# Group norm, self-similarity descriptors, 1x1 convolution residual, then per-plane pooled mixing

A Trainium2 kernel in raw Bass, and a series of changes to it. Each change is traced through the code, then its result is given.

Each image is held in `arena` as four channel tiles of 4096 pixels, with two images alternating by parity, and is processed in eight chunks of 512 pixels. The scalar engine normalises a chunk into `g32` and `gh`, the vector engine adds the low part `gl`, and the tensor engine forms Gram blocks, descriptors and the convolution in PSUM. The gpsimd engine splits the normalised descriptors into `fh` and `fl`, and the sync queue regroups them into `tpair`, from which `tail` adds the descriptor term to the convolution. `conv_out` and `residual` finish each chunk, the planes are stored to DRAM, and a second phase sorts the planes into classes and mixes each plane with its pooled copies. Counted semaphores, with image and chunk numbers in many of the waits, order the engines.

## The inputs

The reference program's inputs, by name, type and shape:

~~~text
x: float32 [16, 512, 64, 64]
L0_conv_W: float32 [512, 537]
L0_conv_bias: float32 [512]
L1_conv_w1: float32 [32, 512]
L1_conv_b1: float32 [32]
L1_conv_w2: float32 [512, 32]
L1_conv_b2: float32 [512]
~~~

## The kernel

This version passes the check below. Parts that the changes do not touch are left out, as marked.

~~~python
import numpy as np
from contextlib import ExitStack
import concourse.bass as bass
from concourse import mybir
P = 128
C, H, W = 512, 64, 64
PIX = H * W
CT = C // P
ROWS = 8
CH = H // ROWS
CW = ROWS * W
NB = H // 2
PAIRS = ROWS // 2
PRING = 2 * PAIRS
AFTER, SAME, BEFORE = range(3)
KS = 5
D = KS * KS
CG = 16
HID = 32
NCLS = 6
SC = 64.0
EPS = 1e-5
EPS_D = 1e-6
RING = 4
LOWEST = -3.4028234663852886e38
PADC = 6
REC = 4
MAGIC = 1.5 * 2.0 ** 23
BUFS = 4
REP = 3 * 32
QUADS = 4
QW = CW // QUADS
def const_arrays():
    p = np.arange(P)
    k, r, j = p // 16, p // 8 % 2, p % 8
    w = 8 * j + k
    band = (np.abs(w[:, None] - w[None, :]) <= KS // 2).astype(np.float32)
    pick = np.zeros((P, 3, 2, QUADS, 32), np.float32)
    for role in range(3):
        for e in range(2):
            for t in range(QUADS):
                di = r + 2 * (1 - role) - e
                rho = (k - 2 * t + 2) % 8
                ok = (np.abs(di) <= KS // 2) & (rho < 6)
                pick[p[ok], role, e, t, (rho * KS + di + 2)[ok]] = 1.0
    ssum = (p[:, None] // 32 == p[None, :] // 32).astype(np.float32) * 2.0 ** -12
    gavg = (p[:, None] // CG == p[None, :] // CG).astype(np.float32) / CG
    ident = np.eye(P, dtype=np.float32)
    before = (p[:, None] < p[None, :]).astype(np.float32)
    ones = np.ones((P, P), np.float32)
    return np.concatenate([band, pick.reshape(P, -1), ssum, gavg, ident, before, ones], axis=1)
CONST_W = P + 3 * 2 * QUADS * 32 + P + 4 * P
def turned_rows():
    rows = np.full((D * KS,), C, np.int64)
    for par in range(2):
        for rho in range(6):
            for di in range(KS):
                if 0 <= rho - par < KS:
                    rows[(rho * KS + di) * 2 + par] = C + di * KS + rho - par
    return rows.reshape(D, KS)
def build(nc, x, wt, wturn, bias, w1t, b1, w2t, b2, consts, out):
    fp32, fp16, i32 = mybir.dt.float32, mybir.dt.float16, mybir.dt.int32
    ALU, ACT, AX = mybir.AluOpType, mybir.ActivationFunctionType, mybir.AxisListType
    B = x.shape[0]
    NC = B * CT
    NPL = NC * P
    NT = -(-(NC + NCLS - 1) // BUFS) * BUFS
    COLS = min(8, NC // 2)
    assert B >= 4 and NC % (2 * COLS) == 0
    nc.disable_value_cache = True
    x_v = x.rearrange("b (t p) h w -> b p t (h w)", p=P)
    wturn_v = wturn.rearrange("a (b n) -> (a b) n", n=C)[0:64, :].rearrange("(m q) n -> m (q n)", q=2)
    out_rows = out.rearrange("b c h w -> (b c) (h w)")
    y_dram = nc.dram_tensor("y_planes", [NPL, PIX], fp32, kind="Internal").ap()
    y_v = y_dram.rearrange("(b t p) n -> b p t n", t=CT, p=P)
    no_out = nc.dram_tensor("no_out", [NT, REC], fp32, kind="Internal").ap()
    rec_dram = nc.dram_tensor("plane_records", [NPL, REC], fp32, kind="Internal").ap()
    ctx = ExitStack()
    with ctx:
        def sem(name):
            return ctx.enter_context(nc.semaphore(name))
        def sb(name, shape, dt):
            return ctx.enter_context(nc.sbuf_tensor(name, shape, dt))
        cst = sb("cst", [P, CONST_W], fp32)
        o = 0
        band = cst[:, o:o + P]; o += P
        pick = cst[:, o:o + 6 * QUADS * 32].rearrange("p (r e t m) -> p r e t m", r=3, e=2, t=QUADS)
        o += 6 * QUADS * 32
        ssum = cst[:, o:o + P]; o += P
        gavg = cst[:, o:o + P]; o += P
        ident = cst[:, o:o + P]; o += P
        before = cst[:, o:o + P]; o += P
        ones = cst[:, o:o + P]; o += P
        bias_sb = sb("bias_sb", [P, CT], fp32)
        epsd = sb("epsd", [P, 1], fp32)
        epsg = sb("epsg", [P, 1], fp32)
# ... lines 97 to 106 left out
        ARENA = 50944
        arena = sb("arena", [P, ARENA], fp32)
        pos = [0]
        def take(n):
            pos[0] += n
            assert pos[0] <= ARENA
            return arena[:, pos[0] - n:pos[0]]
# ... lines 114 to 129 left out
        stage_d = arena[:, CT * PIX + CT * C:CT * PIX + (CT + 2) * C]
        def xs_quarter(par, q):
            return arena[:, bass.ds(par * (CT * PIX), CT * PIX)]\
                .rearrange("p (t n) -> p t n", t=CT)[:, :, q * (PIX // 4):(q + 1) * (PIX // 4)]
# ... lines 134 to 163 left out
        WP = W + 2 * PADC
# ... lines 165 to 179 left out
        psum = ctx.enter_context(nc.psum_tensor("psum", [P, 8, 512], fp32))
# ... lines 181 to 240 left out
        GROUPED = 3 * QUADS * 16
        STATS_CHAIN = 7
        STATS_AT = 4
        def xs(ct, lo, n, par):
            return arena[:, bass.ds(par * (CT * PIX) + (ct * PIX + lo), n)]
        def turned(a):
            return a.rearrange("p (u r j k) -> p u k r j", r=2, j=8, k=8)
        def classed(a):
            return a.rearrange("p (u k r j) -> p u k r j", k=8, r=2, j=8)
        def gram_parts(t):
            parts, row = [], 2 * t
            while row < min(2 * t + 4, H):
                end = min(2 * t + 4, H, (row // (RING * ROWS) + 1) * RING * ROWS)
                parts.append(((row - 2 * t) * W, (row % (RING * ROWS)) * W, (end - row) * W))
                row = end
            return parts
        @block.sync
        def _(sp):
            sp.dma_start(cst[:, :], consts[:, :]).then_inc(s_const, 16)
            sp.dma_start(bias_sb[:, :], bias.rearrange("(t p) -> p t", p=P),
                         allow_slow_non_contiguous=True).then_inc(s_const, 16)
            for q in range(4):
                sp.dma_start(xs_quarter(0, q), x_v[0, :, :, q * 1024:(q + 1) * 1024]).then_inc(x_loaded[q], 16)
                if q == 0:
                    sp.dma_start(stage_w, wt[0:C, :].rearrange("(t p) n -> p t n", p=P)).then_inc(s_const, 16)
                if q == 1:
                    for rep in range(3):
                        sp.dma_start(stage_d[32 * rep:32 * rep + 32, :], wturn_v).then_inc(s_wd_in, 16)
            sp.wait_ge(s_wsplit, 6)
            sp.wait_ge(s_vchain, 1)
            for q in range(4):
                sp.dma_start(xs_quarter(1, q), x_v[1, :, :, q * 1024:(q + 1) * 1024]).then_inc(x_loaded[q], 16)
            def regroup(i, c):
                n, half = i * CH + c, c % 2
                sp.wait_ge(s_th, n + 1)
                if not (isinstance(i, int) and i == 0 and c < 2):
                    sp.wait_ge(s_conv, (n - 1) * CT)
                for rep, src in ((0, fh), (1, fh), (2, fl)):
                    if rep == 2:
                        sp.wait_ge(s_t, n + 1)
                    for t in range(QUADS):
                        sp.dma_start(tpair[32 * rep:32 * rep + 32, half, t * QW:(t + 1) * QW],
                                     src[32 * t:32 * t + 32, half, :]).then_inc(grouped[half], 16)
            def store(i, q):
                sp.wait_ge(s_y, i * (CH * CT) + (q + 1) * 2 * CT)
                sp.dma_start(y_v[bass.ds(i, 1), :, :, q * 1024:(q + 1) * 1024].rearrange("b p t n -> p (b t) n"),
                             xs_quarter(i % 2, q)).then_inc(y_stored[q], 16)
            def load(i, q):
                sp.wait_ge(y_stored[q], (i + 1) * 16)
                sp.dma_start(xs_quarter(i % 2, q),
                             x_v[bass.ds(i + 2, 1), :, :, q * 1024:(q + 1) * 1024].rearrange("b p t n -> p (b t) n"))\
                  .then_inc(x_loaded[q], 16)
            def image(i, prev=True, load_prev=True, load_own=True):
                for c in range(CH):
                    regroup(i, c)
                    if c == 0 and prev:
                        store(i - 1, 3)
                    if c % 2 == 0 and c:
                        store(i, c // 2 - 1)
                    if c < 2 and load_prev:
                        load(i - 1, 2 + c)
                    if c in (4, 6) and load_own:
                        load(i, c // 2 - 2)
                    if c == 2 and not (load_prev or load_own):
                        second_layer_weights()
            def second_layer_weights():
                for q in range(4):
                    sp.wait_ge(y_stored[q], 16 * (B - 1))
                sp.dma_start(w1_sb, w1t.rearrange("(t p) e -> p t e", p=P)).then_inc(s_w12, 16)
                sp.dma_start(w2_sb[0:HID, :], w2t[:, :]).then_inc(s_w12, 16)
                sp.dma_start(b1_sb[0:HID, :], b1.rearrange("(e a) -> e a", a=1)).then_inc(s_w12, 16)
                sp.dma_start(b2_sb, b2.rearrange("(t p) -> p t", p=P), allow_slow_non_contiguous=True).then_inc(s_w12, 16)
            image(0, prev=False, load_prev=False)
            with sp.Fori(1, B - 2) as i:
# ... lines 315 to 317 left out
            store(B - 1, 3)
            sp.wait_ge(s_recs, 1)
            sp.dma_start(rec_dram.rearrange("(n p) e -> p n e", p=P), recs).then_inc(s_rec, 16)
            for q in range(4):
                sp.wait_ge(y_stored[q], 16 * B)
        @block.gpsimd
        def _(pool):
            def image(i):
                for c in range(CH):
                    n = i * CH + c
                    half = c % 2
                    pool.wait_ge(s_fn, n + 1)
                    if not (isinstance(i, int) and i == 0 and c < 2):
                        pool.wait_ge(grouped[half], (i * (CH // 2) + c // 2) * GROUPED)
                    pool.sem_inc(s_issue, 1)
                    pool.tensor_copy(fh[:, half, :], fn).then_inc(s_th, 1)
                    pool.wait_ge(s_th, n + 1)
                    pool.tensor_tensor(fl[:, half, :], fn, fh[:, half, :], ALU.subtract).then_inc(s_t, 1)
            image(0)
            with pool.Fori(1, B) as i:
# ... lines 338 to 347 left out
            def class_of(t):
                return pool.value_load(cls_i[0:1, bass.ds(t, 1)], min_val=0, max_val=NCLS)
# ... lines 350 to 365 left out
            def scatter(t, b):
                pool.wait_ge(s_res, (t + 1) * 8)
                pool.sem_inc(s_issue, 1)
                with pool.If(class_of(t) < NCLS):
                    pool.indirect_dma_start(out=out_rows[:, :],
                                            out_offset=bass.IndirectOffsetOnAxis(ap=idx[:, b:b + 1], axis=0),
                                            in_=bufs[:, b, :], in_offset=None,
                                            bounds_check=NPL - 1, oob_is_err=False).then_inc(written[b], 16)
                with pool.Else():
                    pool.dma_start(no_out[bass.ds(t, 1), :], bufs[0:1, b, 0:REC]).then_inc(written[b], 16)
            def step(t, u):
                if not (isinstance(t, int) and t < 2):
                    pool.wait_ge(written[(u + 2) % BUFS], ((t - 2) // BUFS + 1) * 16 if isinstance(t, int)
                                 else turn_of(t, u - 2))
                if not (isinstance(t, int) and t + 2 >= NT):
                    gather(t + 2, (u + 2) % BUFS)
                if not (isinstance(t, int) and t < 1):
                    scatter(t - 1, (u - 1) % BUFS)
# ... lines 384 to 388 left out
                def turn_of(t, back):
                    return (g + (1 if back >= 0 else 0)) * 16
# ... lines 391 to 398 left out
        def _(act):
            def group_root(k):
                act.wait_ge(s_gavg, 2 * k + 2)
                act.activation(grs[:, :], psum[:, BANK_N, CT:2 * CT], ACT.Sqrt, bias=epsg[:, :]).then_inc(s_gsq, 1)
            def normalise(i, c, first=False, between=None):
                n0 = (i * CH + c) * CT
                act.wait_ge(s_newton, 3 * i + 3)
                if not first:
                    act.wait_ge(s_chunk_used, i * CH + c - RING + 1)
                for ct in range(CT):
                    if not (isinstance(n0, int) and n0 + ct < 2):
                        act.wait_ge(s_gl, n0 + ct - 1)
                    act.sem_inc(s_carry_a, 1)
                    piece = turned(xs(ct, c * CW, CW, i % 2))
                    act.activation(classed(g32[:, ct % 2, :]), piece, ACT.Identity, bias=gbias[:, ct:ct + 1],
                                   scale=grstd[:, ct:ct + 1])
                    act.activation(classed(gh[:, ct, (c % RING) * CW:(c % RING + 1) * CW]), piece, ACT.Identity,
                                   bias=gbias[:, ct:ct + 1], scale=grstd[:, ct:ct + 1]).then_inc(s_gh, 1)
                    if between and ct == 1:
                        between()
            def conv_out(chunk, o):
                n = chunk * CT + o
                act.wait_ge(s_conv, n + 1)
                if isinstance(n, int) and n < 2:
                    pass
                else:
                    act.wait_ge(s_added, n - 1)
                act.activation(turned(relu[:, o % 2, :]), classed(psum[:, o, :]), ACT.Relu, bias=bias_sb[:, o:o + 1],
                               scale=1.0 / (SC * SC)).then_inc(s_relu, 1)
            def after(i, c):
                act.wait_ge(s_turned, i * CH + c + 1)
                half = (c % 2) * PAIRS * P
                n = (PAIRS - 1) * P if c == CH - 1 else PAIRS * P
                act.activation(bq[:, AFTER, half:half + n], psum[:, BANK_N, 0:n], ACT.Copy).then_inc(s_after, 1)
            def image(i, last):
                for c in range(CH):
                    n = i * CH + c
                    first = isinstance(n, int) and n == 0
                    act.wait_ge(s_pick, n + 1)
                    act.activation(sq, psum[:, BANK_A, 0:QW], ACT.Square).then_inc(s_sq, 1)
                    act.wait_ge(s_norm, n + 1)
                    act.activation(sq, psum[:, BANK_N, 0:QW], ACT.Sqrt, bias=epsd[:, :]).then_inc(s_root, 1)
                    if not first:
                        for o in range(CT):
                            conv_out(n - 1, o)
                    if c + 1 < CH:
                        turn = lambda: after(i, c + 1)
                    elif not last:
                        turn = lambda: after(i + 1, 0)
                    else:
                        turn = lambda: None
                    if c + 3 < CH:
                        normalise(i, c + 3, first=first, between=turn)
                    elif not last:
                        normalise(i + 1, c + 3 - CH, between=turn)
                    else:
                        turn()
                    if c == STATS_AT and not last:
                        group_root(i + 1)
            act.wait_ge(s_wsplit, 1)
            group_root(0)
            for c in range(3):
# ... lines 461 to 469 left out
            act.wait_ge(s_smm, 2)
            act.activation(sr, psum[:, 1, 0:NC], ACT.Sqrt, bias=epsg[:, :]).then_inc(s_sroot, 1)
            def pad_plane(t, u):
                act.wait_ge(gathered[u], turns_done(t, u))
                if not (isinstance(t, int) and t == 0):
                    act.wait_ge(s_rows, t)
                with act.If(class_of(t) < NCLS):
                    act.activation(ypad[:, :, PADC:PADC + W], bufs[:, u, :].rearrange("p (h w) -> p h w", w=W),
                                   ACT.Copy).then_inc(s_ypad, 1)
                with act.Else():
                    if not (isinstance(t, int) and t == 0):
                        act.wait_ge(s_ypad, t)
                    act.sem_inc(s_ypad, 1)
            def diagonals(t, u):
                s = u % 2
                if not (isinstance(t, int) and t < 2):
                    act.wait_ge(s_res, (t - 1) * 8)
                for k in range(3):
                    act.activation(diag[:, s, k, :], ident, ACT.Copy, scale=recs_in[:, u, k:k + 1])
                act.activation(const_t[:, s:s + 1], recs_in[:, u, 3:4], ACT.Copy).then_inc(s_diag, 1)
            def results(t, u):
                act.wait_ge(s_diag, t + 1)
                with act.If(class_of(t) < NCLS):
                    for b in range(8):
                        act.wait_ge(s_mix, t * 8 + b + 1)
                        act.activation(bufs[:, u, b * CW:(b + 1) * CW], psum[:, b, :], ACT.Identity,
                                       bias=const_t[:, u % 2:u % 2 + 1]).then_inc(s_res, 1)
                with act.Else():
                    act.wait_ge(s_mix, t * 8 + 8)
                    if not (isinstance(t, int) and t == 0):
                        act.wait_ge(s_res, t * 8)
                    act.sem_inc(s_res, 8)
            def class_of(t):
                return act.value_load(cls_i[0:1, bass.ds(t, 1)], min_val=0, max_val=NCLS)
            def turns_done(t, u):
                return (t // BUFS + 1) * 32 if isinstance(t, int) else turns[0](t, u)
            turns = [None]
            def step(t, u):
                if not (isinstance(t, int) and t + 1 >= NT):
                    pad_plane(t + 1, (u + 1) % BUFS)
                if not (isinstance(t, int) and t == 0):
                    results(t - 1, (u - 1) % BUFS)
                if not (isinstance(t, int) and t + 1 >= NT):
                    diagonals(t + 1, (u + 1) % BUFS)
# ... lines 514 to 519 left out
            with act.Fori(1, NT // BUFS - 1) as g:
                turns[0] = lambda t, u: (g + (2 if u == 0 else 1)) * 32
                for u in range(BUFS):
                    step(g * BUFS + u, u)
            for u in range(BUFS):
                step(NT - BUFS + u, u)
            results(NT - 1, BUFS - 1)
        @block.vector
        def _(dve):
            def split_conv_weights():
                dve.wait_ge(s_const, 48)
                dve.tensor_scalar(stage_w, stage_w, SC, None, ALU.mult).then_inc(s_wsplit, 1)
                dve.wait_ge(s_wsplit, 1)
                dve.tensor_copy(wh, stage_w).then_inc(s_wsplit, 1)
                dve.wait_ge(s_wsplit, 2)
                dve.tensor_tensor(wl, stage_w, wh, ALU.subtract).then_inc(s_wsplit, 1)
            def split_descriptor_weights():
                dve.wait_ge(s_wd_in, 48)
                dve.tensor_scalar(stage_d[0:REP, :], stage_d[0:REP, :], SC, None, ALU.mult).then_inc(s_wsplit, 1)
                dve.wait_ge(s_wsplit, 4)
                dve.tensor_copy(wd[0:REP, :], stage_d[0:REP, :]).then_inc(s_wsplit, 1)
                dve.wait_ge(s_wsplit, 5)
                dve.tensor_tensor(wd[32:64, :], stage_d[32:64, :], wd[32:64, :], ALU.subtract).then_inc(s_wsplit, 1)
            def x_stats(i, q, ct):
                if ct == 0:
                    dve.wait_ge(x_loaded[q], (i + 1) * 16)
                for c in (2 * q, 2 * q + 1):
                    last = dve.bn_stats(bnx[:, ct, c, :], xs(ct, c * CW, CW, i % 2))
                if q == 3 and ct == CT - 1:
                    last.then_inc(s_vchain, 1)
            def group_sums(i):
                b = i * STATS_CHAIN
                dve.wait_ge(s_vchain, b + 1)
                dve.sem_inc(s_carry, 1)
                for ct in range(CT):
                    last = dve.bn_aggr(aggx[:, ct, :], bnx[:, ct, :, :].rearrange("p c s -> p (c s)"))
                last.then_inc(s_xagg, 1)
            def group_spreads(i):
                b = i * STATS_CHAIN
                dve.wait_ge(s_xagg, 2 * i + 1)
                dve.wait_ge(s_gavg, 2 * i + 1)
                dve.tensor_copy(gm[:, :], psum[:, BANK_N, 0:CT]).then_inc(s_vchain, 1)
                dve.wait_ge(s_vchain, b + 2)
                dve.tensor_tensor(gd[:, :], aggx[:, :, 0], gm[:, :], ALU.subtract).then_inc(s_vchain, 1)
                dve.wait_ge(s_vchain, b + 3)
                dve.tensor_tensor(gd[:, :], gd[:, :], gd[:, :], ALU.mult).then_inc(s_vchain, 1)
                dve.wait_ge(s_vchain, b + 4)
                dve.tensor_tensor(gd[:, :], gd[:, :], aggx[:, :, 1], ALU.add).then_inc(s_xagg, 1)
            def group_values(i):
                b = i * STATS_CHAIN
                dve.wait_ge(s_gsq, i + 1)
                dve.reciprocal(gd[:, :], grs[:, :]).then_inc(s_vchain, 1)
                dve.wait_ge(s_vchain, b + 5)
                dve.tensor_tensor(grs[:, :], gd[:, :], gd[:, :], ALU.mult).then_inc(s_vchain, 1)
                dve.wait_ge(s_vchain, b + 6)
                dve.scalar_tensor_tensor(grs[:, :], psum[:, BANK_N, CT:2 * CT], EPS, grs[:, :],
                                         ALU.add, ALU.mult).then_inc(s_vchain, 1)
                dve.wait_ge(s_vchain, b + 7)
                dve.tensor_scalar(grs[:, :], grs[:, :], -0.5 * SC, 1.5 * SC, ALU.mult, ALU.add).then_inc(s_newton, 1)
                dve.wait_ge(s_newton, 3 * i + 1)
                dve.tensor_tensor(grstd[:, :], grs[:, :], gd[:, :], ALU.mult).then_inc(s_newton, 1)
                dve.wait_ge(s_newton, 3 * i + 2)
                dve.scalar_tensor_tensor(gbias[:, :], gm[:, :], -1.0, grstd[:, :], ALU.mult, ALU.mult)\
                    .then_inc(s_newton, 1)
            def low_parts(i, c, stats=None):
                n0 = (i * CH + c) * CT
                slot = slice((c % RING) * CW, (c % RING + 1) * CW)
                for ct in range(CT):
                    dve.wait_ge(s_gh, n0 + ct + 1)
                    dve.tensor_tensor(gl[:, ct, slot], g32[:, ct % 2, :], gh[:, ct, slot],
                                      ALU.subtract).then_inc(s_gl, 1)
                    if stats:
                        stats(ct)
            def mask(i, t):
# ... lines 594 to 596 left out
                if t + 1 < NB and before_:
# ... lines 598 to 600 left out
                    dve.tensor_tensor(dst, psum[:, bank, 0:2 * P].rearrange("p (r n) -> p r n", r=2),
                                      band.unsqueeze(1).to_broadcast([P, 2, P]), ALU.mult).then_inc(s_masked, 1)
                    return
                if t + 1 < NB:
                    dve.tensor_tensor(bq[:, BEFORE, before_:before_ + P], psum[:, bank, P:2 * P], band, ALU.mult)
                dve.tensor_tensor(bq[:, SAME, same:same + P], psum[:, bank, 0:P], band, ALU.mult).then_inc(s_masked, 1)
            def residual(i, c, o):
                n = (i * CH + c) * CT + o
                y = xs(o, c * CW, CW, i % 2)
                dve.wait_ge(s_relu, n + 1)
                dve.tensor_tensor(y, y, relu[:, o % 2, :], ALU.add).then_inc(s_added, 1)
                dve.wait_ge(s_added, n + 1)
                dve.bn_stats(bny[:, o, c, :], y).then_inc(s_y, 1)
            def descriptor(i, c):
                n = i * CH + c
                dve.wait_ge(s_root, n + 1)
                dve.reciprocal(sq, sq).then_inc(s_rinv, 1)
                dve.wait_ge(s_rinv, n + 1)
                if not (isinstance(n, int) and n == 0):
                    dve.wait_ge(s_t, n)
                dve.tensor_tensor(fn, psum[:, BANK_A, 0:QW], sq, ALU.mult).then_inc(s_fn, 1)
            def masks_of(i, c, between):
                if not (isinstance(i, int) and i == 0 and c == 0):
                    dve.wait_ge(s_pick, i * CH + c)
                for k in range(PAIRS):
                    mask(i, PAIRS * c + k)
                    for f in between[k]:
                        f()
            def image(i, first, last):
                for c in range(CH):
                    if c > 0:
                        res = [lambda o=o: residual(i, c - 1, o) for o in range(CT)]
                    elif first:
                        res = []
                    else:
                        res = [lambda o=o: residual(i - 1, CH - 1, o) for o in range(CT)]
                    between = [[lambda: descriptor(i, c)], res[0:1], res[1:2], res[2:4]]
                    if c + 1 < CH:
                        masks_of(i, c + 1, between)
                    elif not last:
                        masks_of(i + 1, 0, between)
                    else:
                        for fs_ in between:
                            for f in fs_:
                                f()
                    if c == 0 and not first:
                        keep_stats(i - 1)
                    if c + 3 < CH:
                        low_parts(i, c + 3, (lambda ct: x_stats(i + 1, c, ct)) if c < 4 and not last else None)
                    elif not last:
                        low_parts(i + 1, c + 3 - CH)
                    if c == STATS_AT - 1 and not last:
                        group_sums(i + 1)
                    if c == STATS_AT and not last:
                        group_spreads(i + 1)
                        group_values(i + 1)
            def keep_stats(i):
                dve.wait_ge(s_y, (i + 1) * CH * CT)
                dve.sem_inc(s_carry, 1)
                for ct in range(CT):
                    ins = dve.bn_aggr(aggy[:, ct, :], bny[:, ct, :, :].rearrange("p c s -> p (c s)"))
                ins.then_inc(s_yagg, 1)
                dve.wait_ge(s_yagg, i + 1)
                dve.tensor_copy(ymv[:, bass.ds(i * (2 * CT), 2 * CT)],
                                aggy[:, :, :].rearrange("p t s -> p (t s)")).then_inc(s_ymv, 1)
            def sort_planes():
                links = [0]
                def link(ins):
                    links[0] += 1
                    ins.then_inc(s_link, 1)
                    dve.wait_ge(s_link, links[0])
# ... lines 672 to 686 left out
                link(dve.scalar_tensor_tensor(scc, psum[:, 0, 0:NC], -1.0, sa, ALU.mult, ALU.mult))
                dve.tensor_tensor(sgap, sd, sa, ALU.mult).then_inc(s_sstat, 1)
                dve.wait_ge(s_w12, 64)
                dve.wait_ge(s_smm, 3)
# ... lines 691 to 714 left out
                link(dve.scalar_tensor_tensor(tmp, fs, 1.0, fb, ALU.add, ALU.add))
                dve.tensor_tensor(recs[:, :, 3], tmp, scc, ALU.mult).then_inc(s_recs, 1)
                dve.wait_ge(s_smm, 6)
                for k in range(NCLS):
# ... lines 719 to 769 left out
            OWN = 22
            def pools(t, s, k):
                used = [0]
                def op(dst, a, b, wait=True, signal=s_own):
                    if wait and used[0]:
                        dve.wait_ge(s_own, t * OWN + used[0])
                    ins = dve.tensor_tensor(dst, a, b, ALU.max)
                    ins.then_inc(signal, 1)
                    if signal is s_own:
                        used[0] += 1
                def window(src, mid, dst, r, signal=s_own):
                    m, w = half_m, half_w
                    op(mid(m, 0, 31 + r), src(1 - r, 31 + r), src(2 - r, 31 + r))
# ... lines 783 to 796 left out
                    op(dst(0), mid(core, 0, 32), src(-r, 32))
                    op(dst(1), mid(core, 0, 32), src(1 + r, 32), wait=False, signal=signal)
                def cols(i, n):
                    return ypad[:, :, PADC + i:PADC + i + 2 * n - 1:2]
                def cols_mid(a, i, n, step=1):
                    return a.rearrange("p (h w) -> p h w", w=36)[:, :, i:i + step * (n - 1) + 1:step]
                def rows(i, n):
                    return hbuf[:, PADC + i:PADC + i + 2 * n - 1:2, :]
                def rows_mid(a, i, n, step=1):
                    return a.rearrange("p (h w) -> p h w", w=W)[:, i:i + step * (n - 1) + 1:step, :]
# ... lines 807 to 818 left out
            def tile(t, s):
                cls_t = dve.value_load(cls_i[0:1, bass.ds(t, 1)], min_val=0, max_val=NCLS)
                def waits():
                    dve.wait_ge(s_ypad, t + 1)
                    if not (isinstance(t, int) and t < 2):
                        dve.wait_ge(s_mix, (t - 1) * 8)
                    if not (isinstance(t, int) and t == 0):
                        dve.wait_ge(s_pool, t)
                def branch(lo, hi):
                    if lo == hi:
# ... lines 829 to 833 left out
                        else:
                            pools(t, s, lo)
                        return
                    mid = (lo + hi) // 2
                    with dve.If(cls_t < mid + 1):
                        branch(lo, mid)
                    with dve.Else():
                        branch(mid + 1, hi)
                branch(0, NCLS)
            dve.memset(epsd[:, :], EPS_D * SC * SC)
            dve.memset(epsg[:, :], EPS)
            for q in range(4):
                for ct in range(CT):
                    x_stats(0, q, ct)
                if q == 0:
                    split_conv_weights()
                if q == 1:
                    split_descriptor_weights()
            group_sums(0)
            group_spreads(0)
            group_values(0)
            for c in range(3):
                low_parts(0, c)
            masks_of(0, 0, [[]] * PAIRS)
            image(0, True, False)
            if B > 2:
                with dve.Fori(1, B - 1) as i:
                    image(i, False, False)
            image(B - 1, False, True)
            for o in range(CT):
                residual(B - 1, CH - 1, o)
            keep_stats(B - 1)
            sort_planes()
            for q in range(4):
                dve.wait_ge(y_stored[q], 16 * B)
            for side in (slice(0, PADC), slice(PADC + W, WP)):
                dve.memset(ypad[:, :, side], LOWEST)
            for side in (slice(0, PADC), slice(PADC + H, H + 2 * PADC)):
                dve.memset(hbuf[:, side, :], LOWEST)
            dve.wait_ge(s_rec, 16)
            for s in range(2):
# ... lines 875 to 882 left out
        def _(pe):
            def product(dst, w, m, k, nk):
                return pe.matmul(dst, w, m, start=(k == 0), stop=(k == nk - 1))
            def gram(i, t):
                if not (isinstance(i, int) and i == 0 and t < 2):
# ... lines 888 to 898 left out
            def conv(i, c, o):
                if not (isinstance(i, int) and i == 0 and c == 0):
                    pe.wait_ge(s_relu, (i * CH + c - 1) * CT + o + 1)
                slot = slice((c % RING) * CW, (c % RING + 1) * CW)
                for ct in range(CT):
                    h, l = wh[:, ct, o * P:(o + 1) * P], wl[:, ct, o * P:(o + 1) * P]
                    dst = psum[:, o, :]
                    pe.matmul(dst, h, gh[:, ct, slot], start=(ct == 0), stop=False)
                    pe.matmul(dst, h, gl[:, ct, slot], start=False, stop=False)
                    last = pe.matmul(dst, l, gh[:, ct, slot], start=False, stop=(ct == CT - 1))
                if o == CT - 1:
                    last.then_inc(s_chunk_used, 1)
            def picks(i, c):
                pe.wait_ge(s_after, i * CH + c + 1)
                if not (isinstance(i, int) and i == 0 and c == 0):
                    pe.wait_ge(s_fn, i * CH + c)
                half = (c % 2) * PAIRS * P
                for e in range(2):
                    for k, role in enumerate((BEFORE, AFTER, SAME)):
                        u0 = 1 if role == BEFORE and c == 0 else 0
                        u1 = PAIRS - 1 if role == AFTER and c == CH - 1 else PAIRS
                        src = bq[:, role, half:half + PAIRS * P]\
                            .rearrange("p (u t q r j) -> p t r q u j", t=QUADS, q=2, r=2, j=8)
                        for t in range(QUADS):
                            dst = psum[32 * t:32 * t + 32, BANK_A, 0:QW]\
                                .rearrange("p (q u r j) -> p r q u j", q=2, r=2, j=8)
                            last = pe.matmul(dst[:, e, :, u0:u1, :], pick[:, role, e, t, :], src[:, t, e, :, u0:u1, :],
                                             start=(e == 0 and k == 0), stop=True, skip_group_check=True)
                last.then_inc(s_pick, 1)
            def turn_blocks(i, c):
                pe.wait_ge(s_masked, i * NB + PAIRS * (c + 1))
                if isinstance(i, int) and i == 0 and c == 0:
                    pe.wait_ge(s_vchain, STATS_CHAIN)
                else:
                    pe.wait_ge(s_root, i * CH + c)
                for t in range(PAIRS * c, min(PAIRS * (c + 1), NB - 1)):
                    last = pe.transpose(psum[:, BANK_N, (t % PAIRS) * P:(t % PAIRS + 1) * P],
                                        bq[:, BEFORE, ((t + 1) % PRING) * P:((t + 1) % PRING + 1) * P], ident)
                last.then_inc(s_turned, 1)
            def norm(i, c, last):
                pe.wait_ge(s_sq, i * CH + c + 1)
                if c == STATS_AT + 1 and not last:
                    pe.wait_ge(s_vchain, (i + 2) * STATS_CHAIN)
                pe.matmul(psum[:, BANK_N, 0:QW], ssum, sq, start=True, stop=True).then_inc(s_norm, 1)
            def tail(i, c):
                half = c % 2
                pe.wait_ge(grouped[half], (i * (CH // 2) + c // 2 + 1) * GROUPED)
                src = tpair[0:REP, half, :].rearrange("p (t q u s) -> p q u t s", t=QUADS, q=2, u=PAIRS)
                for o in range(CT):
                    dst = psum[:, o, :].rearrange("p (u t q s) -> p q u t s", u=PAIRS, t=QUADS, q=2)
                    for par in range(2):
                        last = pe.matmul(dst[:, par], wd[0:REP, par * C + o * P:par * C + (o + 1) * P],
                                         src[:, par], start=False, stop=True, skip_group_check=True)
                    last.then_inc(s_conv, 1)
            def group_average(i):
                pe.wait_ge(s_xagg, 2 * i + 1)
                if not (isinstance(i, int) and i == 0):
                    pe.wait_ge(s_after, (i - 1) * CH + STATS_AT + 2)
                pe.matmul(psum[:, BANK_N, 0:CT], gavg, aggx[:, :, 0], start=True, stop=True).then_inc(s_gavg, 1)
            def group_spread(i):
                pe.wait_ge(s_xagg, 2 * i + 2)
                pe.matmul(psum[:, BANK_N, CT:2 * CT], gavg, gd[:, :], start=True, stop=True).then_inc(s_gavg, 1)
            def image(i, last):
                for c in range(CH):
                    nxt = (i, c + 1) if c + 1 < CH else None if last else (i + 1, 0)
                    convs = list(range(CT))
                    picks(i, c)
                    if nxt:
                        pe.wait_ge(s_gl, (i * CH + min(c + 3, CH)) * CT if c + 1 < CH else ((i + 1) * CH + 2) * CT)
                        gram(nxt[0], PAIRS * nxt[1])
                    norm(i, c, last)
                    if nxt:
                        gram(nxt[0], PAIRS * nxt[1] + 1)
                    if c:
                        tail(i, c - 1)
                    elif not (isinstance(i, int) and i == 0):
                        tail(i - 1, CH - 1)
                    if nxt:
                        gram(nxt[0], PAIRS * nxt[1] + 2)
                        gram(nxt[0], PAIRS * nxt[1] + 3)
                        conv(i, c, convs.pop(0))
                        turn_blocks(*nxt)
                    for n, o in enumerate(convs):
                        conv(i, c, o)
                        if c == STATS_AT and not last and n == 0:
                            group_average(i + 1)
                    if c == STATS_AT and not last:
                        group_spread(i + 1)
            pe.wait_ge(s_wsplit, 6)
            group_average(0)
            group_spread(0)
            for t in range(PAIRS):
                pe.wait_ge(s_gl, (2 if t == PAIRS - 1 else 1) * CT)
                gram(0, t)
            turn_blocks(0, 0)
# ... lines 994 to 1019 left out
            def place(g, u):
                pe.wait_ge(s_at, g + 1)
                for j in range(COLS):
                    last = pe.matmul(psum[:, 6, 0:NT], at_lane[:, u, j, :], at_tile[:, u, j, :],
                                     start=isinstance(g, int) and g == 0 and j == 0, stop=True, skip_group_check=True)
                last.then_inc(s_placed, 1)
# ... lines 1026 to 1045 left out
            def mix_banks(t, u, s, with_small):
                for b in range(8):
                    if not (isinstance(t, int) and t == 0):
                        pe.wait_ge(s_res, (t - 1) * 8 + b + 1)
                    dst = psum[:, b, :]
                    pe.matmul(dst, diag[:, s, 0, :], bufs[:, u, b * CW:(b + 1) * CW], start=True, stop=False)
                    if with_small:
                        pe.matmul(dst, diag[:, s, 1, :], small[:, s, b * ROWS:(b + 1) * ROWS, 1:W + 1],
                                  start=False, stop=False)
                    pe.matmul(dst, diag[:, s, 2, :], big[:, s, b * CW:(b + 1) * CW], start=False, stop=True)\
                      .then_inc(s_mix, 1)
            pe.wait_ge(s_sorted, 1)
            for u in range(BUFS):
                mix(u, u)
            with pe.Fori(1, NT // BUFS) as g:
                for u in range(BUFS):
                    mix(g * BUFS + u, u)
def kernel(x, L0_conv_W, L0_conv_bias, L1_conv_w1, L1_conv_b1, L1_conv_w2, L1_conv_b2):
    import concourse.bacc as _bacc
    from concourse.bass_utils import run_bass_kernel_spmd as _run
    nc = _bacc.Bacc("TRN2", target_bir_lowering=False, num_devices=1)
    ins = {
        "x": x, "wt": L0_conv_W[:, :C].T, "wturn": L0_conv_W.T[turned_rows()].reshape(D, KS * C),
        "bias": L0_conv_bias, "w1t": L1_conv_w1.T, "b1": L1_conv_b1,
        "w2t": L1_conv_w2.T, "b2": L1_conv_b2, "consts": const_arrays(),
    }
    arrays, args = {}, []
    for name, a in ins.items():
        a = np.ascontiguousarray(a)
        arrays[f"in_{name}"] = a
        args.append(nc.dram_tensor(f"in_{name}", a.shape, mybir.dt.from_np(a.dtype), kind="ExternalInput").ap())
    out = nc.dram_tensor("out", x.shape, mybir.dt.float32, kind="ExternalOutput").ap()
    build(nc, *args, out)
    r = _run(nc, [arrays], core_ids=[0])
    return r.results[0]["out"]
~~~

## The check

Each version is built for the chip and then run in the instruction-level simulator with its race detector on. The run must end, and the outputs must be finite and agree with the reference within bounds. A version can fail by a data race (a PSUM bank conflict among them), a semaphore race, a deadlock, NaN or inf, wrong values, a read of memory that it has not written, or a refusal by the build. The simulator fills memory that was never written with NaN and refuses most reads of bytes that still belong to an earlier tile.

## Change 1, to the kernel above

~~~diff
--- before.py
+++ after.py
@@ -51,13 +51,13 @@
     return np.concatenate([band, pick.reshape(P, -1), ssum, gavg, ident, before, ones], axis=1)
 CONST_W = P + 3 * 2 * QUADS * 32 + P + 4 * P
 def turned_rows():
-    rows = np.full((D * KS,), C, np.int64)
+    rows = np.full((32, 2), C, np.int64)
     for par in range(2):
         for rho in range(6):
             for di in range(KS):
                 if 0 <= rho - par < KS:
-                    rows[(rho * KS + di) * 2 + par] = C + di * KS + rho - par
-    return rows.reshape(D, KS)
+                    rows[rho * KS + di, par] = C + di * KS + rho - par
+    return rows
 def build(nc, x, wt, wturn, bias, w1t, b1, w2t, b2, consts, out):
     fp32, fp16, i32 = mybir.dt.float32, mybir.dt.float16, mybir.dt.int32
     ALU, ACT, AX = mybir.AluOpType, mybir.ActivationFunctionType, mybir.AxisListType
@@ -69,7 +69,6 @@
     assert B >= 4 and NC % (2 * COLS) == 0
     nc.disable_value_cache = True
     x_v = x.rearrange("b (t p) h w -> b p t (h w)", p=P)
-    wturn_v = wturn.rearrange("a (b n) -> (a b) n", n=C)[0:64, :].rearrange("(m q) n -> m (q n)", q=2)
     out_rows = out.rearrange("b c h w -> (b c) (h w)")
     y_dram = nc.dram_tensor("y_planes", [NPL, PIX], fp32, kind="Internal").ap()
     y_v = y_dram.rearrange("(b t p) n -> b p t n", t=CT, p=P)
@@ -265,7 +264,7 @@
                     sp.dma_start(stage_w, wt[0:C, :].rearrange("(t p) n -> p t n", p=P)).then_inc(s_const, 16)
                 if q == 1:
                     for rep in range(3):
-                        sp.dma_start(stage_d[32 * rep:32 * rep + 32, :], wturn_v).then_inc(s_wd_in, 16)
+                        sp.dma_start(stage_d[32 * rep:32 * rep + 32, :], wturn[:, :]).then_inc(s_wd_in, 16)
             sp.wait_ge(s_wsplit, 6)
             sp.wait_ge(s_vchain, 1)
             for q in range(4):
@@ -1065,7 +1064,7 @@
     from concourse.bass_utils import run_bass_kernel_spmd as _run
     nc = _bacc.Bacc("TRN2", target_bir_lowering=False, num_devices=1)
     ins = {
-        "x": x, "wt": L0_conv_W[:, :C].T, "wturn": L0_conv_W.T[turned_rows()].reshape(D, KS * C),
+        "x": x, "wt": L0_conv_W[:, :C].T, "wturn": L0_conv_W.T[turned_rows()].reshape(32, 2 * C),
         "bias": L0_conv_bias, "w1t": L1_conv_w1.T, "b1": L1_conv_b1,
         "w2t": L1_conv_w2.T, "b2": L1_conv_b2, "consts": const_arrays(),
     }
~~~

The change builds `wturn` on the host as 32 rows of 2 * `C` values and loads it into `stage_d` directly, without the `wturn_v` view. Two things are to be checked: whether each row and parity half of `wturn` holds the weights that `wturn_v` delivered, and whether `wturn[:, :]` matches the shape of each 32-partition slice of `stage_d`.

The old array had 125 flat entries, with `C + di * KS + rho - par` at entry (5·rho + di)·2 + par. `wturn_v` split 25 rows of 2560 into 125 rows of 512, kept the first 64 and joined neighbours, so its row m held entries 2m and 2m + 1. That is m = 5·rho + di with par 0 and par 1 side by side.

The new code writes the same value to `rows[rho * KS + di, par]`. Entries where `0 <= rho - par < KS` fails keep C in both forms, as do old entries 60 to 63 and new rows 30 and 31. Indexing yields 32 × 2 × 512, and `reshape(32, 2 * C)` puts par 0 in columns 0–511 and par 1 in 512–1023. These are the halves `tail` selects with `par * C`.

`stage_d` spans (CT + 2)·C − CT·C = 1024 columns. Each slice `32 * rep:32 * rep + 32` is therefore 32 × 1024, exactly `wturn[:, :]`. The three loads still add 3 × 16 = 48 to `s_wd_in`, the full total that `dve.wait_ge(s_wd_in, 48)` requires before the scaling reads the rows.

Verdict: it passes the check.

Result: the version passed the check.

## Change 2, to the kernel above

~~~diff
--- before.py
+++ after.py
@@ -535,9 +535,9 @@
                 dve.tensor_tensor(wl, stage_w, wh, ALU.subtract).then_inc(s_wsplit, 1)
             def split_descriptor_weights():
                 dve.wait_ge(s_wd_in, 48)
-                dve.tensor_scalar(stage_d[0:REP, :], stage_d[0:REP, :], SC, None, ALU.mult).then_inc(s_wsplit, 1)
+                dve.tensor_scalar(stage_d, stage_d, SC, None, ALU.mult).then_inc(s_wsplit, 1)
                 dve.wait_ge(s_wsplit, 4)
-                dve.tensor_copy(wd[0:REP, :], stage_d[0:REP, :]).then_inc(s_wsplit, 1)
+                dve.tensor_copy(wd, stage_d).then_inc(s_wsplit, 1)
                 dve.wait_ge(s_wsplit, 5)
                 dve.tensor_tensor(wd[32:64, :], stage_d[32:64, :], wd[32:64, :], ALU.subtract).then_inc(s_wsplit, 1)
             def x_stats(i, q, ct):
~~~

The change widens the scaling of `stage_d` and its copy into `wd` from the first `REP` partitions to the whole views. Two things are to be checked: whether every partition of `stage_d` has been written when `tensor_scalar` reads it, and whether the rows of `wd` from `REP` upward stay out of every product in `tail`.

`stage_d` is `arena[:, CT * PIX + CT * C:CT * PIX + (CT + 2) * C]`, all 128 partitions of columns 18432 to 19455. The loads that fill it are three, `stage_d[32 * rep:32 * rep + 32, :]` for rep 0, 1 and 2, which cover partitions 0 to 95. `dve.wait_ge(s_wd_in, 48)` counts exactly those three.

Image 0 goes to columns 0 to 16383. Image 1 does cover columns 18432 to 19455 on every partition, but its loads stand behind `sp.wait_ge(s_wsplit, 6)`, and the sixth count comes from the last instruction of `split_descriptor_weights`. The widened `tensor_scalar` carries the fourth count, so it reads partitions 96 to 127 of `arena` before they have been written, and the check refuses that read. The widened `tensor_copy` takes the same rows, but waits for that fourth count and so comes second.

`tail` multiplies `wd[0:REP, ...]` with `tpair[0:REP, half, :]`, 96 rows on both sides, so the extra rows enter no product. The Trainium skill's VectorE page describes partition lanes without a cross-lane path. No value that `tail` uses would change; the simulator's rule is what breaks.

Verdict: it reads memory that it has not written, or goes out of bounds.

Result: the version read memory that it had not written, or went out of bounds.

~~~text
RuntimeError: Attempt to read data for sbuf tensor arena (id: 20) accessed memory that's partially uninitialized
~~~

## Change 3, to the kernel above

~~~diff
--- before.py
+++ after.py
@@ -423,7 +423,7 @@
                     pass
                 else:
                     act.wait_ge(s_added, n - 1)
-                act.activation(turned(relu[:, o % 2, :]), classed(psum[:, o, :]), ACT.Relu, bias=bias_sb[:, o:o + 1],
+                act.activation(relu[:, o % 2, :], psum[:, o, :], ACT.Relu, bias=bias_sb[:, o:o + 1],
                                scale=1.0 / (SC * SC)).then_inc(s_relu, 1)
             def after(i, c):
                 act.wait_ge(s_turned, i * CH + c + 1)
~~~

The change makes `conv_out` read `psum[:, o, :]` and write `relu[:, o % 2, :]` in plain column order, without the `classed` and `turned` views. Two things are to be checked: whether `s_relu` and `s_added` still guard each half of `relu` between writer and reader, and whether `relu` holds its pixels in the order of the `xs` slice that `residual` adds.

The activation for n = `chunk * CT + o` still waits for `s_conv` at n + 1 and, from n = 2, for `s_added` at n − 1. That count means the addition of n − 2, the last reader of the same half `o % 2`, is done. `residual` waits for `s_relu` at n + 1 before it reads. The guards are untouched, and the bytes arrive in time.

`normalise` writes `gh` through `classed` from a `turned` piece, so `gh`, and with it the bank `conv` fills, holds pixels in (u k r j) order: column 128u + 16k + 8r + j. `tail` adds to the same order. The slice `xs(o, c * CW, CW, i % 2)` holds (u r j k): pixel 128u + 64r + 8j + k.

The plain activation copies columns one to one, so `relu` stays in (u k r j) order while `residual` adds it to (u r j k). PSUM column 1 is k = 0, r = 0, j = 1, which is image column 8, yet it is added to image column 1. Within each 128 pixels only positions 0 and 127 coincide, so 504 of every 512 sums combine different pixels, and the stored planes and their variances are wrong.

Verdict: it gives wrong values.

Result: the version gave wrong values.

~~~text
output 0 (16, 512, 64, 64): relative error 4.899e-01 (under 2e-2 is asked for); farthest at (15, 340, 49, 39): 12.11021900177002 for -2.4636785984039307
~~~
